# A change to a kernel

A Trainium2 kernel in raw Bass. Each change is traced through the code before it is run; then its result is given, and at the end why.

## The inputs

The reference program's inputs, by name, type and shape:

~~~text
r_dense_features: float32 [2048, 128]
ids: int32 [2048, 26]
tbl_0: float32 [12500, 128]
tbl_1: float32 [125000, 128]
tbl_2: float32 [1000, 128]
tbl_3: float32 [12500, 128]
tbl_4: float32 [1000, 128]
tbl_5: float32 [12500, 128]
tbl_6: float32 [1000, 128]
tbl_7: float32 [1000, 128]
tbl_8: float32 [1000, 128]
tbl_9: float32 [1250, 128]
tbl_10: float32 [1000, 128]
tbl_11: float32 [1250, 128]
tbl_12: float32 [12500, 128]
tbl_13: float32 [1250, 128]
tbl_14: float32 [1000, 128]
tbl_15: float32 [12500, 128]
tbl_16: float32 [1000, 128]
tbl_17: float32 [1250, 128]
tbl_18: float32 [1000, 128]
tbl_19: float32 [12500, 128]
tbl_20: float32 [12500, 128]
tbl_21: float32 [1000, 128]
tbl_22: float32 [12500, 128]
tbl_23: float32 [12500, 128]
tbl_24: float32 [1000, 128]
tbl_25: float32 [1000, 128]
W_top1: float32 [607, 512]
b_top1: float32 [512]
W_top2: float32 [512, 256]
b_top2: float32 [256]
W_top3: float32 [256, 1]
~~~

## The kernel

This version passes the check below. Lines that stand in the diff are not repeated here, as marked.

~~~python
from contextlib import ExitStack
import numpy as np
import concourse.bass as bass
from concourse import mybir
ALU = mybir.AluOpType
ACT = mybir.ActivationFunctionType
F32 = mybir.dt.float32
F32R = mybir.dt.float32r
I32 = mybir.dt.int32
P = 128
FEATURES = 26
VECTORS = FEATURES + 1
SLOT = 32
QUAD = P // SLOT
GROUPS = 4
JJ = -(-VECTORS // GROUPS)
SUBS = 2
TILE = SUBS * P
BATCHES = 4
# ... lines 20 to 47 stand in the diff
def build_dlrm_tower(nc, ids, looked_ids, dense, tables, small_tables, w1_pairs, w1_dense, b1, w2, b2, w3, eye,
                     row_numbers, out):
    tiles = dense.shape[0] // TILE
    ctx = ExitStack()
    with ctx:
        def sb(name, shape, dt):
            return ctx.enter_context(nc.sbuf_tensor(name, shape, dt))
        def psum(name, shape):
            return ctx.enter_context(nc.psum_tensor(name, shape, F32))
        def sem(name):
# ... lines 58 to 63 stand in the diff
        w2_hi = sb("w2_hi", [P, M1, UPPER2], F32R)
        w2_lo = sb("w2_lo", [P, M1, UPPER2], F32R)
        w3_sb = sb("w3_sb", [P, M2], F32)
        b1_sb = sb("b1_sb", [P, M1], F32)
        b2_sb = sb("b2_sb", [P, M2], F32)
        eye_sb = sb("eye_sb", [P, P], F32)
        rown_sb = sb("rown_sb", [P, CHUNKS], F32)
        table_hi = sb("table_hi", [P, NL, CHUNKS, P], F32R)
# ... lines 72 to 78 stand in the diff
        x_lo = sb("x_lo", [P, TILE], F32R)
        pairs_hi = sb("pairs_hi", [P, JJ, TILE], F32R)
        pairs_lo = sb("pairs_lo", [P, JJ, TILE], F32R)
        r1_hi = sb("r1_hi", [P, M1, TILE], F32R)
        r1_lo = sb("r1_lo", [P, M1, TILE], F32R)
        work = sb("work", [P, SUBS * JJ * P + (M1 + M2 + 1) * TILE], F32)
        at = SUBS * JJ * P
        pairs = [work[:, u * JJ * P:(u + 1) * JJ * P].rearrange("p (k s) -> p k s", k=JJ)
                 for u in range(SUBS)]
        r1 = work[:, at:at + M1 * TILE].rearrange("p (m s) -> p m s", m=M1)
        r2 = work[:, at + M1 * TILE:at + (M1 + M2) * TILE].rearrange("p (m s) -> p m s", m=M2)
# ... lines 90 to 111 stand in the diff
        rows_in = [sem(f"rows_in{u}") for u in range(SUBS)]
        rows_used = [sem(f"rows_used{u}") for u in range(SUBS)]
        gathering = sem("gathering")
        spread_in = sem("spread_in")
        onehot_made = sem("onehot_made")
        onehot_used = sem("onehot_used")
        turned = [sem(f"turned{b}") for b in range(2)]
        vectors_out = [sem(f"vectors_out{b}") for b in range(2)]
        x_hi_out = sem("x_hi_out")
        products = [sem(f"products{b}") for b in range(2)]
        act_moved = sem("act_moved")
        dve_moved = sem("dve_moved")
        pairs_hi_out = sem("pairs_hi_out")
        pairs_split = sem("pairs_split")
        layer = [sem(f"layer{b}") for b in range(2)]
        layer_read = [sem(f"layer_read{b}") for b in range(2)]
        r1_split = sem("r1_split")
        stored = sem("stored")
        y_sent = sem("y_sent")
# ... lines 131 to 168 stand in the diff
                for u in range(SUBS):
                    pool.wait_ge(idx_in[u], t * 16 + 16)
                    pool.wait_ge(rows_used[u], t + FREE)
                    pool.sem_inc(gathering, 1)
                    for n, f in enumerate(GATHERED):
                        nc.gpsimd.indirect_dma_start(
                            rows[u][:, n, :], None, tables[f],
                            bass.IndirectOffsetOnAxis(ap=idx[u][:, f:f + 1], axis=0),
                        ).then_inc(rows_in[u], 16)
# ... lines 178 to 185 stand in the diff
                    bank_free(t, b)
                to = ps_v[bank_of(b)][:, (l % 2) * TILE:(l % 2 + 1) * TILE]
# ... lines 188 to 223 stand in the diff
                for n, (stationary, moving) in enumerate(terms):
                    last = nc.tensor.matmul(ps_h[bank][0:m, 0:TILE], stationary, moving,
                                            start=n == 0, stop=n == len(terms) - 1)
                last.then_inc(layer[bank], 1)
            def three(w_hi, w_lo, a_hi, a_lo):
# ... lines 229 to 235 stand in the diff
                    terms += three(w1_hi[:, k, c], w1_lo[:, k, c], pairs_hi[:, k, :], pairs_lo[:, k, :])
                tower_step(t, m, terms)
            def layer2(t, m):
                if m == 0:
                    pe.wait_ge(r1_split, t * M1 + M1)
                c = slice(m * P, m * P + P)
                terms = []
                for k in range(M1):
                    terms += three(w2_hi[:, k, c], w2_lo[:, k, c], r1_hi[:, k, :], r1_lo[:, k, :])
                tower_step(t, M1 + m, terms)
            def layer3(t):
# ... lines 247 to 275 stand in the diff
                layer2(tiles - 1, m)
# ... lines 277 to 286 stand in the diff
        def share(u, k, s, g):
            n = len(range(g, VECTORS, GROUPS))
            frm = ps_g[k % 2][SLOT * s:SLOT * s + SLOT, :, s * VECTORS + g:(s + 1) * VECTORS:GROUPS]
            first = k * BQ * QUAD + s
            to = pairs[u][SLOT * g:SLOT * g + SLOT, 0:n, first:first + (BQ - 1) * QUAD + 1:QUAD]
            return to, frm.rearrange("p q j -> p j q")
        @block.scalar
# ... lines 294 to 308 stand in the diff
                act.wait_ge(products[k % 2], t * (SUBS * 2) + (u * 2 + k // 2 + 1))
                for s in ACT_SAMPLES:
# ... lines 311 to 320 stand in the diff
                frm = ps_h[bank][:, 0:TILE]
                if step < M1:
                    bias = b1_sb[:, step:step + 1]
                    nc.scalar.activation(r1[:, step, :], frm, ACT.Relu, bias=bias)
                    last = nc.scalar.activation(r1_hi[:, step, :], frm, ACT.Relu, bias=bias)
                elif step < M1 + M2:
                    m = step - M1
                    last = nc.scalar.activation(r2[:, m, :], frm, ACT.Relu, bias=b2_sb[:, m:m + 1])
                else:
# ... lines 330 to 418 stand in the diff
                    nc.vector.tensor_copy(to, frm).then_inc(vectors_out[1], 1)
            def dense_out(t, u):
                dve.wait_ge(x_hi_out, t * SUBS + (u + 1))
                nc.vector.tensor_tensor(x_lo[:, u * P:(u + 1) * P], vectors[:, u * P:(u + 1) * P, VECTORS - 1],
                                        x_hi[:, u * P:(u + 1) * P].bitcast(F32), ALU.subtract)
            def move(t, u, k):
                dve.wait_ge(products[k % 2], t * (SUBS * 2) + (u * 2 + k // 2 + 1))
                for s in DVE_SAMPLES:
# ... lines 427 to 436 stand in the diff
                nc.vector.tensor_tensor(r1_lo[:, m, :], r1[:, m, :], r1_hi[:, m, :].bitcast(F32),
# ... lines 438 to 507 stand in the diff
    row = {}
    at = P + FEATURES
    for i in range(FEATURES):
        row[i, FEATURES] = P + i
        for j in range(i + 1, FEATURES):
            row[i, j] = at
            at += 1
    where = np.full((JJ, GROUPS, SLOT), -1)
    for j in range(VECTORS):
        for i in range(j):
            where[j // GROUPS, j % GROUPS, i] = row[min(ORDER[i], ORDER[j]), max(ORDER[i], ORDER[j])]
    return where.reshape(JJ, P)
def kernel(**inputs):
    import concourse.bacc as bacc
    from concourse.bass_utils import run_bass_kernel_spmd
    a = {k: np.asarray(v) for k, v in inputs.items()}
    where = pair_rows()
    w1 = a["W_top1"]
    w1_pairs = np.zeros((JJ, P, UPPER1), w1.dtype)
    w1_pairs[where >= 0] = w1[where[where >= 0]]
    small = np.zeros((NL, CHUNKS * P, P), np.float32)
    for l, f in enumerate(LOOKED_UP):
        small[l, :len(a[f"tbl_{f}"])] = a[f"tbl_{f}"]
    data = {
        "ids": a["ids"],
        "looked_ids": np.ascontiguousarray(a["ids"][:, LOOKED_UP].T),
        "dense": a["r_dense_features"],
        "small_tables": np.ascontiguousarray(small.reshape(NL, CHUNKS, P, P).transpose(2, 0, 1, 3)),
        "w1_pairs": np.ascontiguousarray(w1_pairs.transpose(1, 0, 2)),
        "w1_dense": np.stack([w1[:P], w1[-P:]], axis=1),
        "b1": np.ascontiguousarray(a["b_top1"].reshape(M1, P).T),
        "w2": a["W_top2"],
        "b2": np.ascontiguousarray(a["b_top2"].reshape(M2, P).T),
        "w3": np.ascontiguousarray(a["W_top3"].reshape(M2, P).T),
        "eye": np.eye(P, dtype=np.float32),
        "row_numbers": np.arange(CHUNKS * P, dtype=np.float32).reshape(CHUNKS, P).T.copy(),
    }
    for f in GATHERED:
        data[f"tbl_{f}"] = a[f"tbl_{f}"]
    nc = bacc.Bacc("TRN2", target_bir_lowering=False, num_devices=1)
    d = {k: nc.dram_tensor(f"in_{k}", v.shape, mybir.dt.from_np(v.dtype), kind="ExternalInput").ap()
         for k, v in data.items()}
    out = nc.dram_tensor("out_y", (a["ids"].shape[0], 1), F32, kind="ExternalOutput").ap()
    build_dlrm_tower(nc, d["ids"], d["looked_ids"], d["dense"], {f: d[f"tbl_{f}"] for f in GATHERED}, d["small_tables"],
                     d["w1_pairs"], d["w1_dense"], d["b1"], d["w2"], d["b2"], d["w3"], d["eye"],
                     d["row_numbers"], out)
    r = run_bass_kernel_spmd(nc, [{f"in_{k}": v for k, v in data.items()}], core_ids=[0])
    return r.results[0]["out_y"]
~~~

## The check

Each version is built for the chip and then run in the instruction-level simulator with its race detector on. The run must end, and the outputs must be finite and agree with the reference within bounds. A version can fail by a data race, a semaphore race, a deadlock, NaN or inf, wrong values, a read of memory that it has not written, or a refusal by the build. The simulator fills memory that was never written with NaN and refuses most reads of bytes that still belong to an earlier tile. The race detector takes semaphore waits and drains, with what follows from them, as order. Queue order serves between TensorE's matmuls and transposes, except in the row-tile case below; on another engine it does not order a compute instruction's write after an earlier compute instruction's read, whatever the distance. It also counts as data races, when nothing orders them, two engines on one PSUM bank and 32-partition quadrant, reads included; two matmuls from different row tiles of one tiling mode into one bank and quadrant; and two Pool instructions in which different Q7 cores both read or both write the same 16 partitions, the cores being counted from each operand's start partition. A wait on an engine's compute instruction covers its earlier compute instructions. Most reads of SBUF or PSUM bytes last written under another tensor's name are refused, padding included.

## Change 1, to the kernel above

~~~diff
--- before.py
+++ after.py
@@ -20,28 +20,35 @@
 BQ = P // QUAD // BATCHES
 UPPER1, UPPER2 = 512, 256
 M1, M2 = UPPER1 // P, UPPER2 // P
-LOOKED_UP = [2, 4, 6, 7, 8, 10]
+LOOKED_UP = [2, 4, 6, 7, 8]
 GATHERED = [f for f in range(FEATURES) if f not in LOOKED_UP]
 ORDER = LOOKED_UP + GATHERED + [FEATURES]
 NL, NG = len(LOOKED_UP), len(GATHERED)
 CHUNKS = 8
 HALVES = 2
 HC = CHUNKS // HALVES
-LB = NL // 2
+RING = 2
+LB = -(-NL // 2)
 GB = -(-(NG + 1) // 4)
 BLOCKS = LB + SUBS * GB
+TURNED_AFTER_STEP = [[0, 1], [2, 3], [4, 5]]
+TURNED_AFTER_BATCH = [[], [], [], [0, 1, 2, 3, 4, 5]]
 ACT_SAMPLES, DVE_SAMPLES = (0, 1, 2), (3,)
 FREE = 1
 BANKS = 2
 def gathered_block(u, g):
-    return g if u == 0 else GB + LB + g
+    return LB + u * GB + g
 def looked_up_block(l):
-    return GB + l // 2
+    return l // 2
+def ends_block(l):
+    return l % 2 == 1 or l == NL - 1
 LAST_OF_ROWS = [gathered_block(u, GB - 1) for u in range(SUBS)]
 def bank_of(block):
     return block % 2
 def blocks_in(bank, blocks=BLOCKS):
     return (blocks - bank + 1) // 2
+def bank_uses(t, block):
+    return t * blocks_in(bank_of(block)) + blocks_in(bank_of(block), block)
 def gathered_vectors(g):
     return range(4 * g, min(4 * g + 4, NG + 1))
 STEPS = M1 + M2 + 1
@@ -58,6 +65,8 @@
             return ctx.enter_context(nc.semaphore(name))
         w1_hi = sb("w1_hi", [P, JJ, UPPER1], F32R)
         w1_lo = sb("w1_lo", [P, JJ, UPPER1], F32R)
+        wd_raw = sb("wd_raw", [P, 2, UPPER1], F32)
+        w2_raw = sb("w2_raw", [P, M1, UPPER2], F32)
         wd_sum = sb("wd_sum", [P, UPPER1], F32)
         wd_hi = sb("wd_hi", [P, UPPER1], F32R)
         wd_lo = sb("wd_lo", [P, UPPER1], F32R)
@@ -72,7 +81,7 @@
         table_lo = sb("table_lo", [P, NL, CHUNKS, P], F32R)
         idx = [sb(f"idx{u}", [P, FEATURES], I32) for u in range(SUBS)]
         spread = sb("spread", [P, NL, TILE], I32)
-        onehot = sb("onehot", [P, CHUNKS, TILE], F32R)
+        onehot = sb("onehot", [P, RING, CHUNKS, TILE], F32R)
         rows = [sb(f"rows{u}", [P, NG + 1, P], F32) for u in range(SUBS)]
         vectors = sb("vectors", [P, TILE, SLOT], F32)
         x_hi = sb("x_hi", [P, TILE], F32R)
@@ -90,22 +99,25 @@
         y = work[0:1, at + (M1 + M2) * TILE:at + (M1 + M2 + 1) * TILE]
         w1_raw = work[:, 0:JJ * UPPER1].rearrange("p (k n) -> p k n", k=JJ)
         stage = vectors[:].rearrange("p s v -> p (s v)")
-        table_raw = stage[:, 0:NL * CHUNKS * P].rearrange("p (f c d) -> p f c d", f=NL, c=CHUNKS)
-        at = NL * CHUNKS * P
-        wd_raw = stage[:, at:at + 2 * UPPER1].rearrange("p (c n) -> p c n", c=2)
-        w2_raw = stage[:, at + 2 * UPPER1:at + 2 * UPPER1 + M1 * UPPER2].rearrange("p (k n) -> p k n", k=M1)
+        one = CHUNKS * P
+        in_vectors = [stage[:, i * one:(i + 1) * one] for i in range(2)]
+        in_rows = [rows[1][:].rearrange("p v d -> p (v d)")[:, i * one:(i + 1) * one] for i in range(2)]
+        in_work = [work[:, i * one:(i + 1) * one] for i in range(NL - 4)]
+        table_raw = [x.rearrange("p (c d) -> p c d", c=CHUNKS) for x in in_vectors + in_rows + in_work]
         ps_v = [psum(f"ps_v{b}", [P, 512]) for b in range(2)]
         ps_g = [psum(f"ps_g{b}", [P, BQ, P]) for b in range(2)]
         ps_h = [psum(f"ps_h{b}", [P, 512]) for b in range(2)]
-        constants_in = sem("constants_in")
-        tables_in = sem("tables_in")
+        rown_in = sem("rown_in")
+        eye_in = sem("eye_in")
+        table_in = [sem(f"table_in{l}") for l in range(NL)]
         small_weights_in = sem("small_weights_in")
         w1_in = sem("w1_in")
         rounded = sem("rounded")
         summed = sem("summed")
-        tables_split = sem("tables_split")
+        table_split = sem("table_split")
+        work_free = sem("work_free")
         weights_split = sem("weights_split")
-        stage_read = sem("stage_read")
+        w1_split = sem("w1_split")
         pads_zeroed = sem("pads_zeroed")
         idx_in = [sem(f"idx_in{u}") for u in range(SUBS)]
         dense_in = [sem(f"dense_in{u}") for u in range(SUBS)]
@@ -131,38 +143,61 @@
         block = ctx.enter_context(nc.Block())
         @block.sync
         def _(sp):
-            def load_spread(t):
-                sp.dma_start(spread[:], looked_ids[:, bass.ds(t * TILE, TILE)].partition_broadcast(P)
-                             ).then_inc(spread_in, 16)
-            def load_idx(t, u):
-                sp.dma_start(idx[u][:], ids[bass.ds(t * TILE + u * P, P), :]).then_inc(idx_in[u], 16)
-            def load_dense(t, u):
-                sp.dma_start(rows[u][:, NG, :], dense[bass.ds(t * TILE + u * P, P), :]
-                             ).then_inc(dense_in[u], 16)
-            def store(t):
+            def samples(x, n, ahead, u=0, count=TILE):
+                return x[ahead * TILE + u * P:, :][bass.ds(n * TILE, count), :]
+            def load_spread(n, ahead):
+                sp.dma_start(spread[:], looked_ids[:, ahead * TILE:][:, bass.ds(n * TILE, TILE)]
+                             .partition_broadcast(P)).then_inc(spread_in, 16)
+            def load_idx(n, ahead, u):
+                sp.dma_start(idx[u][:], samples(ids, n, ahead, u, P)).then_inc(idx_in[u], 16)
+            def load_dense(n, ahead, u):
+                sp.dma_start(rows[u][:, NG, :], samples(dense, n, ahead, u, P)).then_inc(dense_in[u], 16)
+            def store(n, ahead):
                 bank = (STEPS - 1) % 2
-                sp.wait_ge(layer_read[bank], t * blocks_in(bank, STEPS) + (blocks_in(bank, STEPS) + FREE))
-                sp.dma_start(out[bass.ds(t * TILE, TILE), :].rearrange("b o -> o b"), y).then_inc(stored, 16)
-                sp.wait_ge(stored, t * 16 + 16)
+                sp.wait_ge(layer_read[bank], n * blocks_in(bank, STEPS)
+                           + ((ahead + 1) * blocks_in(bank, STEPS) + FREE))
+                sp.dma_start(samples(out, n, ahead).rearrange("b o -> o b"), y).then_inc(stored, 16)
+                sp.wait_ge(stored, n * 16 + (ahead + 1) * 16)
                 sp.sem_inc(y_sent, 1)
             sp.sem_inc(y_sent, FREE)
-            for u in range(SUBS):
-                load_idx(0, u)
-            load_spread(0)
-            sp.dma_start(rown_sb[:], row_numbers).then_inc(constants_in, 16)
-            sp.dma_start(eye_sb[:], eye).then_inc(constants_in, 16)
-            for u in range(SUBS):
-                load_dense(0, u)
-            with sp.Fori(0, tiles - 1) as t:
-                sp.wait_ge(onehot_made, t * (NL * HALVES) + NL * HALVES)
-                load_spread(t + 1)
-                for u in range(SUBS):
-                    sp.wait_ge(rows_in[u], t * (16 * NG) + 16 * NG)
-                    load_idx(t + 1, u)
-                    sp.wait_ge(rows_used[u], t + (1 + FREE))
-                    load_dense(t + 1, u)
-                store(t)
-            store(tiles - 1)
+            load_idx(0, 0, 0)
+            load_spread(0, 0)
+            sp.dma_start(rown_sb[:], row_numbers).then_inc(rown_in, 16)
+            for l in range(NL):
+                sp.dma_start(table_raw[l], small_tables[:, l]).then_inc(table_in[l], 16)
+                if l == 1:
+                    load_idx(0, 0, 1)
+                    sp.dma_start(eye_sb[:], eye).then_inc(eye_in, 16)
+                if l == 3:
+                    sp.dma_start(wd_raw[:], w1_dense).then_inc(small_weights_in, 16)
+                    sp.dma_start(w2_raw[:], w2.rearrange("(k p) n -> p k n", p=P)).then_inc(small_weights_in, 16)
+            load_dense(0, 0, 0)
+            sp.wait_ge(rows_used[1], FREE)
+            load_dense(0, 0, 1)
+            sp.wait_ge(work_free, 1)
+            sp.dma_start(w1_raw, w1_pairs).then_inc(w1_in, 16)
+            def load_next(n, ahead, u):
+                sp.wait_ge(rows_in[u], n * (16 * NG) + ahead * (16 * NG))
+                load_idx(n, ahead, u)
+                sp.wait_ge(rows_used[u], n + (ahead + FREE))
+                load_dense(n, ahead, u)
+            def load_next_spread(n, ahead):
+                sp.wait_ge(onehot_made, n * (NL * HALVES) + ahead * (NL * HALVES))
+                load_spread(n, ahead)
+            load_next(0, 1, 0)
+            load_next_spread(0, 1)
+            load_next(0, 1, 1)
+            load_next(0, 2, 0)
+            load_next_spread(0, 2)
+            store(0, 0)
+            load_next(0, 2, 1)
+            with sp.Fori(0, tiles - 3) as t:
+                load_next(t, 3, 0)
+                load_next_spread(t, 3)
+                store(t, 1)
+                load_next(t, 3, 1)
+            store(0, tiles - 2)
+            store(0, tiles - 1)
         @block.gpsimd
         def _(pool):
             with pool.Fori(0, tiles) as t:
@@ -178,8 +213,7 @@
         @block.tensor
         def _(pe):
             def bank_free(t, b):
-                bank = bank_of(b)
-                pe.wait_ge(vectors_out[bank], t * blocks_in(bank) + (blocks_in(bank, b) + FREE))
+                pe.wait_ge(vectors_out[bank_of(b)], bank_uses(t, b) + FREE)
             def look_up(t, l):
                 b = looked_up_block(l)
                 if l % 2 == 0:
@@ -188,36 +222,37 @@
                 for c in range(CHUNKS):
                     if c % HC == 0:
                         pe.wait_ge(onehot_made, t * (NL * HALVES) + (l * HALVES + c // HC + 1))
-                    nc.tensor.matmul(to, table_hi[:, l, c, :], onehot[:, c, :], start=c == 0, stop=False)
-                    last = nc.tensor.matmul(to, table_lo[:, l, c, :], onehot[:, c, :],
+                    nc.tensor.matmul(to, table_hi[:, l, c, :], onehot[:, l % RING, c, :], start=c == 0, stop=False)
+                    last = nc.tensor.matmul(to, table_lo[:, l, c, :], onehot[:, l % RING, c, :],
                                             start=False, stop=c == CHUNKS - 1)
                     if c % HC == HC - 1:
-                        last.then_inc(turned[bank_of(b)] if l % 2 and c == CHUNKS - 1 else onehot_used, 1)
-            def turn(t, u):
-                pe.wait_ge(rows_in[u], t * (16 * NG) + 16 * NG)
-                pe.wait_ge(dense_in[u], t * 16 + 16)
-                for g in range(GB):
+                        last.then_inc(turned[bank_of(b)] if ends_block(l) and c == CHUNKS - 1 else onehot_used, 1)
+            def turn(t, u, some):
+                for g in some:
+                    if g == 0:
+                        pe.wait_ge(rows_in[u], t * (16 * NG) + 16 * NG)
+                        pe.wait_ge(dense_in[u], t * 16 + 16)
                     b = gathered_block(u, g)
                     bank_free(t, b)
                     for n, v in enumerate(gathered_vectors(g)):
                         last = nc.tensor.transpose(ps_v[bank_of(b)][:, n * P:(n + 1) * P],
                                                    rows[u][:, v, :], eye_sb[:])
                     last.then_inc(turned[bank_of(b)], 1)
-            def multiply_pairs(t, u):
-                ready = gathered_block(1, 0) if u == 0 else BLOCKS
+            def vectors_ready(t, u):
+                ready = gathered_block(u + 1, 0)
                 for bank in range(2):
                     pe.wait_ge(vectors_out[bank], t * blocks_in(bank) + (blocks_in(bank, ready) + FREE))
-                for k in range(BATCHES):
-                    before = t * (SUBS * BATCHES) + (u * BATCHES + k - 1 + BANKS)
-                    pe.wait_ge(act_moved, before)
-                    pe.wait_ge(dve_moved, before)
-                    for q in range(BQ):
-                        s = u * P + (k * BQ + q) * QUAD
-                        last = nc.tensor.matmul(
-                            ps_g[k % 2][:, q, 0:QUAD * VECTORS],
-                            vectors[:, s:s + QUAD, :].rearrange("p s v -> p (s v)"),
-                            vectors[:, s:s + QUAD, 0:VECTORS], start=True, stop=True)
-                    last.then_inc(products[k % 2], 1)
+            def multiply_pairs(t, u, k):
+                before = t * (SUBS * BATCHES) + (u * BATCHES + k - 1 + BANKS)
+                pe.wait_ge(act_moved, before)
+                pe.wait_ge(dve_moved, before)
+                for q in range(BQ):
+                    s = u * P + (k * BQ + q) * QUAD
+                    last = nc.tensor.matmul(
+                        ps_g[k % 2][:, q, 0:QUAD * VECTORS],
+                        vectors[:, s:s + QUAD, :].rearrange("p s v -> p (s v)"),
+                        vectors[:, s:s + QUAD, 0:VECTORS], start=True, stop=True)
+                last.then_inc(products[k % 2], 1)
             def tower_step(t, step, terms, m=P):
                 bank = step % 2
                 pe.wait_ge(layer_read[bank], t * blocks_in(bank, STEPS) + (step // 2 + FREE))
@@ -229,7 +264,7 @@
                 return [(w_hi, a_hi), (w_lo, a_hi), (w_hi, a_lo)]
             def layer1(t, m):
                 if m == 0:
-                    pe.wait_ge(pairs_split, t * SUBS + SUBS)
+                    pe.wait_ge(pairs_split, t * (SUBS * 2) + SUBS * 2)
                 c = slice(m * P, m * P + P)
                 terms = three(wd_hi[:, c], wd_lo[:, c], x_hi[:], x_lo[:])
                 for k in range(JJ):
@@ -247,29 +282,43 @@
                 for step in range(M1, M1 + M2):
                     pe.wait_ge(layer_read[step % 2], t * blocks_in(step % 2, STEPS) + (step // 2 + 1 + FREE))
                 tower_step(t, M1 + M2, [(w3_sb[:, m:m + 1], r2[:, m, :]) for m in range(M2)], m=1)
-            pe.wait_ge(constants_in, 16 * 2)
+            for l in range(NL):
+                pe.wait_ge(table_split, l + 1)
+                look_up(0, l)
+            pe.wait_ge(eye_in, 16)
+            turn(0, 0, range(GB))
             pe.wait_ge(pads_zeroed, 1)
-            turn(0, 0)
-            pe.wait_ge(tables_split, 1)
-            for l in range(NL):
-                look_up(0, l)
-            multiply_pairs(0, 0)
-            turn(0, 1)
-            multiply_pairs(0, 1)
+            vectors_ready(0, 0)
+            for k in range(BATCHES):
+                multiply_pairs(0, 0, k)
+            turn(0, 1, range(GB))
             pe.wait_ge(weights_split, 1)
             with pe.Fori(0, tiles - 1) as t:
-                turn(t + 1, 0)
-                for m in range(M1):
-                    layer1(t, m)
-                    look_up(t + 1, m)
+                vectors_ready(t, 1)
+                for k in range(BATCHES):
+                    multiply_pairs(t, 1, k)
+                look_up(t + 1, 0)
+                look_up(t + 1, 1)
+                layer1(t, 0)
+                look_up(t + 1, 2)
+                layer1(t, 1)
+                look_up(t + 1, 3)
+                layer1(t, 2)
+                layer1(t, 3)
+                look_up(t + 1, 4)
                 layer2(t, 0)
-                look_up(t + 1, 4)
+                turn(t + 1, 0, TURNED_AFTER_STEP[0])
                 layer2(t, 1)
-                look_up(t + 1, 5)
+                turn(t + 1, 0, TURNED_AFTER_STEP[1])
                 layer3(t)
-                turn(t + 1, 1)
-                multiply_pairs(t + 1, 0)
-                multiply_pairs(t + 1, 1)
+                turn(t + 1, 0, TURNED_AFTER_STEP[2])
+                vectors_ready(t + 1, 0)
+                for k in range(BATCHES):
+                    multiply_pairs(t + 1, 0, k)
+                    turn(t + 1, 1, TURNED_AFTER_BATCH[k])
+            vectors_ready(tiles - 1, 1)
+            for k in range(BATCHES):
+                multiply_pairs(tiles - 1, 1, k)
             for m in range(M1):
                 layer1(tiles - 1, m)
             for m in range(M2):
@@ -277,10 +326,11 @@
             layer3(tiles - 1)
         def block_places(b):
             bank = ps_v[bank_of(b)]
-            if GB <= b < GB + LB:
-                return (bank[:].rearrange("p (v s) -> p v s", v=2),
-                        vectors[:, :, 2 * (b - GB):2 * (b - GB) + 2].rearrange("p s v -> p v s"))
-            u, g = (0, b) if b < GB else (1, b - GB - LB)
+            if b < LB:
+                n = min(2, NL - 2 * b)
+                return (bank[:, 0:n * TILE].rearrange("p (v s) -> p v s", v=n),
+                        vectors[:, :, 2 * b:2 * b + n].rearrange("p s v -> p v s"))
+            u, g = divmod(b - LB, GB)
             n, first = len(gathered_vectors(g)), NL + 4 * g
             return (bank[:, 0:n * P].rearrange("p (v s) -> p v s", v=n),
                     vectors[:, u * P:(u + 1) * P, first:first + n].rearrange("p s v -> p v s"))
@@ -294,15 +344,14 @@
         def _(act):
             def block_out(t, b):
                 if bank_of(b) == 0:
-                    act.wait_ge(turned[0], t * blocks_in(0) + (blocks_in(0, b) + 1))
+                    act.wait_ge(turned[0], bank_uses(t, b) + 1)
                     if b in LAST_OF_ROWS:
                         act.sem_inc(rows_used[LAST_OF_ROWS.index(b)], 1)
                     frm, to = block_places(b)
                     nc.scalar.copy(to, frm).then_inc(vectors_out[0], 1)
             def dense_out(t, u):
                 b = gathered_block(u, GB - 1)
-                bank = bank_of(b)
-                act.wait_ge(vectors_out[bank], t * blocks_in(bank) + (blocks_in(bank, b) + 1 + FREE))
+                act.wait_ge(vectors_out[bank_of(b)], bank_uses(t, b) + (1 + FREE))
                 nc.scalar.copy(x_hi[:, u * P:(u + 1) * P], vectors[:, u * P:(u + 1) * P, VECTORS - 1]
                                ).then_inc(x_hi_out, 1)
             def move(t, u, k):
@@ -311,10 +360,12 @@
                     for g in range(GROUPS):
                         last = nc.scalar.copy(*share(u, k, s, g))
                 last.then_inc(act_moved, 1)
-            def round_pairs(t, u):
-                act.wait_ge(act_moved, t * (SUBS * BATCHES) + ((u + 1) * BATCHES + BANKS))
-                act.wait_ge(dve_moved, t * (SUBS * BATCHES) + ((u + 1) * BATCHES + BANKS))
-                nc.scalar.copy(pairs_hi[:, :, u * P:(u + 1) * P], pairs[u]).then_inc(pairs_hi_out, 1)
+            def round_pairs(t, u, h):
+                moved = u * BATCHES + (h + 1) * BATCHES // 2 + BANKS
+                act.wait_ge(act_moved, t * (SUBS * BATCHES) + moved)
+                act.wait_ge(dve_moved, t * (SUBS * BATCHES) + moved)
+                a, b = h * P // 2, (h + 1) * P // 2
+                nc.scalar.copy(pairs_hi[:, :, u * P + a:u * P + b], pairs[u][:, :, a:b]).then_inc(pairs_hi_out, 1)
             def layer_out(t, step):
                 bank = step % 2
                 act.wait_ge(layer[bank], t * blocks_in(bank, STEPS) + (step // 2 + 1))
@@ -330,89 +381,87 @@
                     act.wait_ge(y_sent, t + FREE)
                     last = nc.scalar.copy(y, ps_h[bank][0:1, 0:TILE])
                 last.then_inc(layer_read[bank], 1)
-            for u in range(SUBS):
-                act.sem_inc(rows_used[u], FREE)
+            act.sem_inc(rows_used[0], FREE)
             act.sem_inc(vectors_out[0], FREE)
             act.sem_inc(act_moved, BANKS)
             for bank in range(2):
                 act.sem_inc(layer_read[bank], FREE)
-            act.dma_start(table_raw, small_tables).then_inc(tables_in, 16)
-            act.dma_start(wd_raw, w1_dense).then_inc(small_weights_in, 16)
-            act.dma_start(w2_raw, w2.rearrange("(k p) n -> p k n", p=P)).then_inc(small_weights_in, 16)
             act.dma_start(w3_sb[:], w3).then_inc(small_weights_in, 16)
             act.dma_start(b1_sb[:], b1).then_inc(small_weights_in, 16)
             act.dma_start(b2_sb[:], b2).then_inc(small_weights_in, 16)
-            act.dma_start(w1_raw, w1_pairs).then_inc(w1_in, 16)
-            act.wait_ge(tables_in, 16)
             for l in range(NL):
-                nc.scalar.copy(table_hi[:, l], table_raw[:, l]).then_inc(rounded, 1)
+                act.wait_ge(table_in[l], 16)
+                nc.scalar.copy(table_hi[:, l], table_raw[l]).then_inc(rounded, 1)
+                if l == 1:
+                    act.wait_ge(table_split, 2)
+                if l == 3:
+                    block_out(0, looked_up_block(0))
             act.wait_ge(small_weights_in, 16 * 5)
-            nc.scalar.copy(w2_hi[:], w2_raw).then_inc(rounded, 1)
+            nc.scalar.copy(w2_hi[:], w2_raw[:]).then_inc(rounded, 1)
+            block_out(0, looked_up_block(4))
+            act.wait_ge(w1_in, 16)
+            nc.scalar.copy(w1_hi[:], w1_raw).then_inc(rounded, 1)
+            for g in range(GB):
+                block_out(0, gathered_block(0, g))
+            dense_out(0, 0)
             act.wait_ge(summed, 1)
             nc.scalar.copy(wd_hi[:], wd_sum[:]).then_inc(rounded, 1)
-            act.wait_ge(w1_in, 16)
-            nc.scalar.copy(w1_hi[:], w1_raw).then_inc(rounded, 1)
-            act.wait_ge(stage_read, 1)
-            act.wait_ge(pads_zeroed, 1)
-            for b in range(GB):
-                block_out(0, b)
-            dense_out(0, 0)
-            for b in range(GB, GB + LB):
-                block_out(0, b)
             act.wait_ge(pads_zeroed, 2)
             for k in range(BATCHES):
                 move(0, 0, k)
-            round_pairs(0, 0)
-            for b in range(GB + LB, BLOCKS):
-                block_out(0, b)
+                if k % 2:
+                    round_pairs(0, 0, k // 2)
+            for g in range(GB):
+                block_out(0, gathered_block(1, g))
             dense_out(0, 1)
-            for k in range(BATCHES):
-                move(0, 1, k)
             with act.Fori(0, tiles - 1) as t:
-                round_pairs(t, 1)
-                for b in range(GB):
-                    block_out(t + 1, b)
-                for step in range(M1):
-                    layer_out(t, step)
-                    if step % 2:
-                        block_out(t + 1, looked_up_block(step))
+                for k in range(BATCHES):
+                    move(t, 1, k)
+                    if k % 2:
+                        round_pairs(t, 1, k // 2)
+                block_out(t + 1, looked_up_block(1))
+                for m in range(M1):
+                    layer_out(t, m)
+                block_out(t + 1, looked_up_block(4))
+                for n in range(3):
+                    layer_out(t, M1 + n)
+                    for g in TURNED_AFTER_STEP[n]:
+                        block_out(t + 1, gathered_block(0, g))
                 dense_out(t + 1, 0)
-                layer_out(t, M1)
-                layer_out(t, M1 + 1)
-                block_out(t + 1, looked_up_block(5))
-                layer_out(t, M1 + M2)
-                for b in range(GB + LB, BLOCKS):
-                    block_out(t + 1, b)
-                dense_out(t + 1, 1)
                 for k in range(BATCHES):
                     move(t + 1, 0, k)
-                round_pairs(t + 1, 0)
-                for k in range(BATCHES):
-                    move(t + 1, 1, k)
-            round_pairs(tiles - 1, 1)
+                    if k % 2:
+                        round_pairs(t + 1, 0, k // 2)
+                    for g in TURNED_AFTER_BATCH[k]:
+                        block_out(t + 1, gathered_block(1, g))
+                dense_out(t + 1, 1)
+            for k in range(BATCHES):
+                move(tiles - 1, 1, k)
+                if k % 2:
+                    round_pairs(tiles - 1, 1, k // 2)
             for step in range(STEPS):
                 layer_out(tiles - 1, step)
         @block.vector
         def _(dve):
             def half_used(t, l, h):
-                if l % 2 and h == HALVES - 1:
+                if ends_block(l) and h == HALVES - 1:
                     b = looked_up_block(l)
-                    dve.wait_ge(turned[bank_of(b)], t * blocks_in(bank_of(b)) + (blocks_in(bank_of(b), b) + 1))
+                    dve.wait_ge(turned[bank_of(b)], bank_uses(t, b) + 1)
                 else:
                     dve.wait_ge(onehot_used, t * (NL * HALVES - LB) + (l * HALVES - l // 2 + h + 1))
-            def make_onehot(t, l, first=False):
-                for h in range(HALVES):
-                    if l:
-                        half_used(t, l - 1, h)
+            def make_onehot(t, l, halves=range(HALVES), first=False):
+                for h in halves:
+                    if l >= RING:
+                        half_used(t, l - RING, h)
                     elif not first:
-                        half_used(t - 1, NL - 1, h)
+                        half_used(t - 1, max(i for i in range(NL) if i % RING == l), h)
                     for c in range(h * HC, (h + 1) * HC):
-                        last = nc.vector.tensor_scalar(onehot[:, c, :], spread[:, l, :], rown_sb[:, c:c + 1],
+                        last = nc.vector.tensor_scalar(onehot[:, l % RING, c, :], spread[:, l, :], rown_sb[:, c:c + 1],
                                                        None, ALU.is_equal)
                     last.then_inc(onehot_made, 1)
             def block_out(t, b):
                 if bank_of(b) == 1:
-                    dve.wait_ge(turned[1], t * blocks_in(1) + (blocks_in(1, b) + 1))
+                    dve.wait_ge(turned[1], bank_uses(t, b) + 1)
                     if b in LAST_OF_ROWS:
                         dve.sem_inc(rows_used[LAST_OF_ROWS.index(b)], 1)
                     frm, to = block_places(b)
@@ -427,10 +476,11 @@
                     for g in range(GROUPS):
                         last = nc.vector.tensor_copy(*share(u, k, s, g))
                 last.then_inc(dve_moved, 1)
-            def split_pairs(t, u):
-                dve.wait_ge(pairs_hi_out, t * SUBS + (u + 1))
-                nc.vector.tensor_tensor(pairs_lo[:, :, u * P:(u + 1) * P], pairs[u],
-                                        pairs_hi[:, :, u * P:(u + 1) * P].bitcast(F32), ALU.subtract
+            def split_pairs(t, u, h):
+                dve.wait_ge(pairs_hi_out, t * (SUBS * 2) + (u * 2 + h + 1))
+                a, b = h * P // 2, (h + 1) * P // 2
+                nc.vector.tensor_tensor(pairs_lo[:, :, u * P + a:u * P + b], pairs[u][:, :, a:b],
+                                        pairs_hi[:, :, u * P + a:u * P + b].bitcast(F32), ALU.subtract
                                         ).then_inc(pairs_split, 1)
             def split_r1(t, m):
                 dve.wait_ge(layer_read[m % 2], t * blocks_in(m % 2, STEPS) + (m // 2 + 1 + FREE))
@@ -438,70 +488,83 @@
                                         ALU.subtract).then_inc(r1_split, 1)
             dve.sem_inc(vectors_out[1], FREE)
             dve.sem_inc(dve_moved, BANKS)
-            dve.wait_ge(tables_in, 16)
-            for l in range(NL):
-                dve.wait_ge(rounded, l + 1)
-                last = nc.vector.tensor_tensor(table_lo[:, l], table_raw[:, l], table_hi[:, l].bitcast(F32), ALU.subtract)
-            last.then_inc(tables_split, 1)
+            def split_table(l, done):
+                dve.wait_ge(rounded, done)
+                nc.vector.tensor_tensor(table_lo[:, l], table_raw[l], table_hi[:, l].bitcast(F32),
+                                        ALU.subtract).then_inc(table_split, 1)
+            dve.wait_ge(rown_in, 16)
+            dve.wait_ge(spread_in, 16)
+            make_onehot(0, 0, first=True)
+            split_table(0, 1)
+            split_table(1, 2)
+            make_onehot(0, 1, first=True)
+            split_table(2, 3)
+            make_onehot(0, 2)
+            split_table(3, 4)
+            dve.wait_ge(table_split, 4)
+            dve.sem_inc(rows_used[1], FREE)
+            make_onehot(0, 3)
+            split_table(4, 5)
+            dve.wait_ge(table_split, 5)
+            dve.sem_inc(work_free, 1)
+            make_onehot(0, 4)
+            block_out(0, looked_up_block(3))
+            for g in range(GB):
+                block_out(0, gathered_block(0, g))
+                if g == 1:
+                    nc.vector.memset(vectors[:, :, VECTORS:SLOT], 0.0).then_inc(pads_zeroed, 1)
             dve.wait_ge(small_weights_in, 16 * 5)
             nc.vector.tensor_tensor(wd_sum[:], wd_raw[:, 0, :], wd_raw[:, 1, :], ALU.add).then_inc(summed, 1)
-            dve.wait_ge(rounded, NL + 1)
-            nc.vector.tensor_tensor(w2_lo[:], w2_raw, w2_hi[:].bitcast(F32), ALU.subtract).then_inc(stage_read, 1)
-            dve.wait_ge(stage_read, 1)
-            nc.vector.memset(vectors[:, :, VECTORS:SLOT], 0.0).then_inc(pads_zeroed, 1)
-            dve.wait_ge(constants_in, 16 * 2)
-            dve.wait_ge(spread_in, 16)
-            make_onehot(0, 0, first=True)
             dve.wait_ge(rounded, NL + 2)
-            nc.vector.tensor_tensor(wd_lo[:], wd_sum[:], wd_hi[:].bitcast(F32), ALU.subtract)
-            dve.wait_ge(rounded, NL + 3)
-            nc.vector.tensor_tensor(w1_lo[:], w1_raw, w1_hi[:].bitcast(F32), ALU.subtract).then_inc(weights_split, 1)
-            dve.wait_ge(weights_split, 1)
+            nc.vector.tensor_tensor(w1_lo[:], w1_raw, w1_hi[:].bitcast(F32), ALU.subtract).then_inc(w1_split, 1)
+            dve.wait_ge(w1_split, 1)
             for u in range(SUBS):
                 last = nc.vector.memset(pairs[u][SLOT * (GROUPS - 1):P, JJ - 1, :], 0.0)
             last.then_inc(pads_zeroed, 1)
-            for b in range(GB):
-                block_out(0, b)
-            for l in range(1, NL):
-                make_onehot(0, l)
-                if l == 1:
-                    dense_out(0, 0)
-                if l % 2 == 0:
-                    block_out(0, looked_up_block(l - 1))
-            block_out(0, looked_up_block(NL - 1))
+            dense_out(0, 0)
             for k in range(BATCHES):
                 move(0, 0, k)
-            split_pairs(0, 0)
-            for b in range(GB + LB, BLOCKS):
-                block_out(0, b)
+                if k % 2:
+                    split_pairs(0, 0, k // 2)
+            nc.vector.tensor_tensor(w2_lo[:], w2_raw[:], w2_hi[:].bitcast(F32), ALU.subtract)
+            dve.wait_ge(rounded, NL + 3)
+            nc.vector.tensor_tensor(wd_lo[:], wd_sum[:], wd_hi[:].bitcast(F32), ALU.subtract).then_inc(weights_split, 1)
+            for g in range(GB):
+                block_out(0, gathered_block(1, g))
             dense_out(0, 1)
-            for k in range(BATCHES):
-                move(0, 1, k)
             with dve.Fori(0, tiles - 1) as t:
-                block_out(t + 1, 1)
-                split_pairs(t, 1)
-                for b in range(2, GB):
-                    block_out(t + 1, b)
                 dve.wait_ge(spread_in, t * 16 + 32)
-                make_onehot(t + 1, 0)
-                for m in range(M1):
-                    if m < M1 - 1:
-                        split_r1(t, m)
-                        make_onehot(t + 1, m + 1)
-                split_r1(t, M1 - 1)
-                dense_out(t + 1, 0)
+                for k in range(BATCHES):
+                    move(t, 1, k)
+                    if k == 2:
+                        split_pairs(t, 1, 0)
+                    if k < 3:
+                        make_onehot(t + 1, k // HALVES, [k % HALVES])
+                split_pairs(t, 1, 1)
+                make_onehot(t + 1, 1, [1])
+                make_onehot(t + 1, 2)
+                split_r1(t, 0)
+                make_onehot(t + 1, 3)
+                split_r1(t, 1)
                 block_out(t + 1, looked_up_block(3))
                 make_onehot(t + 1, 4)
-                make_onehot(t + 1, 5)
-                for b in range(GB + LB, BLOCKS):
-                    block_out(t + 1, b)
-                dense_out(t + 1, 1)
+                split_r1(t, 2)
+                split_r1(t, 3)
+                for g in sum(TURNED_AFTER_STEP, []):
+                    block_out(t + 1, gathered_block(0, g))
+                dense_out(t + 1, 0)
                 for k in range(BATCHES):
                     move(t + 1, 0, k)
-                split_pairs(t + 1, 0)
-                for k in range(BATCHES):
-                    move(t + 1, 1, k)
-            split_pairs(tiles - 1, 1)
+                    if k == 2:
+                        split_pairs(t + 1, 0, 0)
+                    for g in TURNED_AFTER_BATCH[k]:
+                        block_out(t + 1, gathered_block(1, g))
+                split_pairs(t + 1, 0, 1)
+                dense_out(t + 1, 1)
+            for k in range(BATCHES):
+                move(tiles - 1, 1, k)
+                if k % 2:
+                    split_pairs(tiles - 1, 1, k // 2)
             for m in range(M1):
                 split_r1(tiles - 1, m)
 def pair_rows():
~~~

### Trace

1. Inventory, in diff order.
- Constants: NL 6→5, NG 20→21, `RING`, new block order, `ends_block`, `bank_uses`.
- Buffers: `wd_raw`, `w2_raw` become tensors; `onehot` gains a ring dimension; tables are staged in `vectors`, `rows[1]` and `work`.
- Semaphores: `rown_in`, `eye_in`, `table_in[l]`, `table_split`, `work_free`, `w1_split` replace older ones.
- SP: new prologue; loads run ahead, with the loop at `tiles - 3`.
- PE: ringed lookups, `turn` in parts, `multiply_pairs` per batch, new loop order.
- `block_places`: one-vector last lookup block.
- ACT: new prologue and loop order; `round_pairs` by halves.
- DVE: ringed onehot, `split_table`, halved `split_pairs`, new order.

2. Space per partition, in bytes. w1 pair 28672; wd_raw, w2_raw and the three wd buffers 14336; w2 pair 8192; w3, b1, b2, eye, rown 576; table pair 40960; idx 208; spread 5120; onehot 16384; rows 22528; vectors 32768; x pair 2048; pairs pair 14336; r1 pair 8192; work 14336. The total is 208656. The Trainium skill's SBUF page gives 224 KiB less 16 KiB scratch, about 208 KiB. The roughly 4,200 left exceeds any rounding of the few small tensors. PSUM is unchanged: 2 + 4 + 2 banks.

3. Block numbers. GB = ceil(22/4) = 6, LB = 3, BLOCKS = 15. Lookups are blocks 0, 1, 2; u=0 is 3..8; u=1 is 9..14. Bank 0 has 8 blocks, bank 1 has 7. `bank_uses(0,8)` = 4 and `bank_uses(0,14)` = 7. Block 2 holds only l=4: `n = min(2, NL - 2 * b)` = 1, so only columns 0:256, which l=4 writes, are read. Last gathered group: n=2, first=25, so dense lands in slot 26 = VECTORS-1. `turned` rises at l=1, 3, 4, and `onehot_used` 10-3 = 7 times a tile, matching `NL * HALVES - LB`.

4. Can the ring be overwritten early? l=2 waits for l=0's halves (`onehot_used` 1, 2); l=3 waits 3, then `turned[0]` ≥ 1; l=4 waits 4, 5. The next tile's l=0 waits for old l=4, and l=1 for old l=3, both right by `l % RING`. In the loop the made order is (0,0),(0,1),(1,0),(1,1),2,3,4, as PE expects.

5. Who reads staging before it is reused?
- `vectors`: ACT waits `table_split` 2 before block 0, which covers both engines' reads. DVE's first write there follows `table_split` 5.
- `rows[1]`: DVE does `wait_ge(table_split, 4)` then `sem_inc(rows_used[1], FREE)`; split 4 needed `rounded` 4, so ACT's reads are done. The gather and dense load both wait for that.
- `work`: SP waits `work_free`, after split 5.

All views keep the underlying tensor's name.

6. Can `rows_used[1]`, now raised by DVE and later ACT, be confused? ACT's increment needs block 14 turned, hence `rows_in[1]` and `dense_in[1]`, hence both waits at 1 already passed. It is ordered.

7. Weights. `rounded` runs tables 1..5, w2 6, w1 7, wd 8. DVE waits NL+2 = 7 before w1_lo, which also covers w2_hi, and 8 before wd_lo. `w1_split` precedes the pads memset over `w1_raw`; ACT waits `pads_zeroed` 2 before writing pairs. `weights_split` comes last and covers w1_lo, w2_lo and wd_lo. The DVE read of wd_sum is ordered through `summed` and ACT.

8. Prologue deadlock? DVE onehot 0, splits 0 and 1, onehot 1, split 2; onehot 2 needs PE lookup 0, which has `table_split` 1. ACT's block 0 needs lookup 1, already supplied. Lookup 4 needs `vectors_out[0]` ≥ 2, given by that block 0. ACT waits `w1_in` after block 2; `work_free` depends on `rounded` 5, before that point. ACT waits `summed` after blocks 4, 6, 8; DVE gets there after blocks 3, 5, 7. No cycle.

9. Loop, trip t. Multiplies of (t,1) need blocks 9..14, copied before. In `make_onehot`, DVE onehots 0 and 1 wait only for tile t's lookups. Onehot 2 waits for lookup (t+1,0), which PE issues before layer1. Layer1 waits `pairs_split` 4t+4: two halves from u=0, two from u=1, all issued earlier on DVE. Lookup 3 precedes layer1(t,2), and DVE makes onehot 3 before `split_r1(t,1)`. Block 4's turn needs block 2, which ACT copies before layer_out(t,4). Block 6 needs block 4, which follows layer_out(t,4); block 8 needs 6. Layer3 needs layer_out(t,5), which waits for nothing beyond block 4. The loop advances.

10. Half pairs. Batch k fills columns 32k..32k+31, so h=0 is batches 0, 1. The wait is u*4 + 2(h+1) + 2 beyond 8t: for u=0, h=0 it is 4, the two initial credits plus two moves. DVE splits h=0 after move 2, which needs only moves of batch 0. Can `pairs[u]` be rewritten while split still reads it? Products of the next tile follow layer1, which waited for every split. `pairs_hi` is rewritten after ACT waited for that layer1's results; `pairs_lo` after `split_r1(t,3)`.

11. Are `vectors` slots overwritten under a reader? Lookup blocks write both sample halves, but PE issues lookup (t+1) after all multiplies (t,1), and `turned` covers earlier PE work. For slot 26, dense_out reads on DVE precede `pairs_split`, hence layer1(t), hence the turns of t+1; ACT's read precedes `x_hi_out`, which DVE awaits. x_hi/x_lo are rewritten after layer1(t), and are ready because DVE's dense_out precedes its split of u=1.

12. SP order. Before `store(0, 0)` stands `load_next(0, 2, 0)`, needing `rows_used[0]` ≥ 3: tile 1's block 8, copied after layer_out(0,6), which needs `y_sent` ≥ 1, the initial credit. In general `load_next(t,3,0)` needs block 8 of tile t+2, after `y_sent` t+2, i.e. `store(t)`, already issued. DVE's spread wait for tile 2 depends on work of trip 0 only. Loads cover tiles 0, 1, 2, then 3..tiles-1; stores cover 0, 1..tiles-3, then the last two. The store wait is 4(n+ahead+1)+1 on `layer_read[0]`, correct for four steps in that bank.

13. Other operands: `small_weights_in` totals 80 from five DMAs and is waited for only in full. ACT and DVE read `ps_g` in different quadrants, which the Trainium skill's PSUM page measures as collision-free. Table 10 joins GATHERED, and `ORDER` matches the slot order and feeds `pair_rows`.

14. The forecast is a pass. The riskiest new access is the gather into `rows[1]` over staged tables 2 and 3; `dve.wait_ge(table_split, 4)` before the FREE increment closes it. The remaining doubt is the narrow space margin and the long cross-engine order.

Verdict before the run: it passes the check (chance of passing: 88 in 100).

### Result

The version passed the check.

## Why change 1 passed

A near version read memory that it had not written, or went out of bounds:

~~~text
RuntimeError: Attempt to read data for sbuf tensor vectors (id: 28) accessed memory that's partially uninitialized
~~~

From that version to this one:

~~~diff
--- before.py
+++ after.py
@@ -402,6 +402,6 @@
             act.wait_ge(w1_in, 16)
             nc.scalar.copy(w1_hi[:], w1_raw).then_inc(rounded, 1)
-            for b in range(GB):
-                block_out(0, b)
+            for g in range(GB):
+                block_out(0, gathered_block(0, g))
             dense_out(0, 0)
             act.wait_ge(summed, 1)
~~~

The weak place is ACT's prologue, because lookups now come first in the block order. With `gathered_block(0, g)` the loop names blocks 3 to 8, and ACT copies the even ones, 4, 6 and 8. Block 8 fills slots 25 and 26, and `dense_out` reads slot 26.

Its wait is `bank_uses(t, b) + (1 + FREE)` = 4 + 2 = 6 on `vectors_out[0]`. The credit gives 1, blocks 0 and 2 give 2, and blocks 4, 6 and 8 give 3. So 6 means that block 8 is copied.

The near version kept `block_out(0, b)` for b in 0 to 5, where ACT copies 0, 2 and 4. Blocks 0 and 2 had been copied, so their waits on `turned[0]` pass again, and the two repeats and block 4 raise the count from 3 to 6 with blocks 6 and 8 never copied. The wait passes on a count that no longer stands for block 8.

Tables 0 and 1 staged in `vectors` cover 2048 of 8192 floats, samples 0 to 63. Slot 26 of samples 64 to 127 was never written, which fits "partially uninitialized". The message names `vectors` but no reader; `dense_out(0, 0)` on ACT is the likely one. The deciding rule, a counting wait proves the increments up to its count, whichever blocks made them, comes from the code; the refusal comes from the message.

The trace in hindsight. The forecast was right. Steps 3 and 8 decided it: the new block numbers with dense in slot 26, and ACT passing "blocks 4, 6, 8" in the prologue. The trace did not sum `vectors_out[0]` to the 6 that `dense_out(0, 0)` needs, and named the staging in `rows[1]` as the riskiest access instead.

Step 10 is false as a general statement: "DVE splits h=0 after move 2" holds in the loop only; in the prologue and for u=1 of the last tile `if k % 2` places it after move 1. The ordering still holds there, through `pairs_hi_out`.

The space total recounts to 208656 bytes, leaving about 4,200. The pass settles the doubts of step 14, the space margin and the cross-engine order, for the build and the simulator; a chip run is not run.

To carry over. When blocks are renumbered, list for each engine the blocks that every prologue loop really copies, and check that a counting wait is reached by the block whose bytes are then read, not by a repeat of an earlier one.
